# A change to a kernel

A Trainium2 kernel in raw Bass. Each change is traced through the code before it is run; then its result is given, and at the end why.

## The inputs

From the reference program:

~~~python
kernel_name = 'mk_xattn_seq_d4_seqx_r8_913f70'
~~~

The reference program's inputs, by name, type and shape:

~~~text
x: float32 [4, 512, 128]
ctx_2048: float32 [4, 77, 256]
mask_S_fk1: float32 [512]
mask_S_fk0: float32 [512]
L0_xattn_Wq: float32 [128, 1024]
L0_xattn_Wk: float32 [256, 1024]
L0_xattn_Wv: float32 [256, 1024]
L0_xattn_Wo: float32 [1024, 128]
L0_xattn_bo: float32 [128]
L0_xattn_token_indices_A: int32 [2]
L0_xattn_token_indices_B: int32 [2]
L1_xattn_wq: float32 [128, 128]
L1_xattn_wk: float32 [256, 32]
L1_xattn_wv: float32 [256, 32]
L1_xattn_wo: float32 [128, 128]
L1_xattn_norm_w: float32 [128]
L2_xattn_Wq: float32 [128, 1024]
L2_xattn_Wk: float32 [256, 1024]
L2_xattn_Wv: float32 [256, 1024]
L2_xattn_Wo: float32 [1024, 128]
L2_xattn_bo: float32 [128]
L2_xattn_token_indices_A: int32 [2]
L2_xattn_token_indices_B: int32 [2]
L3_xattn_Wq: float32 [128, 1024]
L3_xattn_Wk: float32 [256, 1024]
L3_xattn_Wv: float32 [256, 1024]
L3_xattn_Wo: float32 [1024, 128]
L3_xattn_bo: float32 [128]
L3_xattn_token_indices_A: int32 [2]
L3_xattn_token_indices_B: int32 [2]
~~~

## The kernel

This version passes the check below.

~~~python
from contextlib import ExitStack
import concourse.bass as bass
from concourse import mybir
F32 = mybir.dt.float32
F32R = mybir.dt.float32r
I32 = mybir.dt.int32
ALU = mybir.AluOpType
ACT = mybir.ActivationFunctionType
AX = mybir.AxisListType
LAYERS = 4
BATCH, SEQ, C = 4, 512, 128
KEYS, CTX = 77, 256
HEADS, HDIM = 16, 64
INNER = HEADS * HDIM
P = 128
TILES = BATCH * SEQ // P
TPB = SEQ // P
HK = HEADS * KEYS
BK = BATCH * KEYS
CHUNKS = [(c * P, min(P, HK - c * P)) for c in range((HK + P - 1) // P)]
QUADS = [CHUNKS[0:4], CHUNKS[4:8], CHUNKS[8:10]]
NQ = len(QUADS)
HPB = 4
HALF = 2 * HPB
OUT_PARTS = [(0, 3), (3, 6), (6, 8), (8, 10)]
KC = CTX // P
PAIRS = INNER // P
SUPPRESS = 20.0
RING = 3
MARKED = 4
N_WDMA = 7
N_CONST = 9
NORM_W, SCALE, MEAN, EPS, BO = range(5)
TURN_BANK, OUT_BANK = 4, 7
def core_steps(tiles):
    for s in tiles:
        if s >= 8 and s % TPB == 0:
            yield "residual", s // TPB - 2
        if s + 2 < TILES:
            yield "scores", s + 2
        if s + 1 < TILES:
            yield "softmax", s + 1
        if s >= TPB:
            yield "output", s - TPB
        yield "turn", s
        if s >= 8 and s % TPB == 1:
            yield "split", s // TPB - 2
START = [("scores", 0), ("vw", 0), ("vw", 1), ("scores", 1), ("softmax", 0), ("vw", 2), ("vw", 3)]
PREP = ([("turn_w", 0), ("kv", 0), ("kv", 1)]
        + [x for c in range(PAIRS) for x in ([("kv", c + 1)] if 1 <= c < PAIRS - 1 else []) + [("m", c)]]
        + [("w", c) for c in range(PAIRS)] + [("norm", 0)])
ATTEND = START + list(core_steps(range(TILES)))
SCHEDULE = (START + list(core_steps(range(14))) + PREP[0:1] + list(core_steps([14])) + PREP[1:3]
            + list(core_steps([15])) + PREP[3:4] + [("residual", 2), ("output", 12)] + PREP[4:6]
            + [("split", 2), ("output", 13)] + PREP[6:8] + [("output", 14)] + PREP[8:10] + [("output", 15)]
            + PREP[10:12] + [("residual", 3), ("split", 3)] + PREP[12:])
LAST = (ATTEND + [("residual", 2), ("output", 12), ("output", 13), ("final", 0), ("output", 14), ("final", 1),
                  ("output", 15), ("final", 2), ("residual", 3), ("final", 3)])
def build(nc, x, ctx, wq, wk, wv, wo, small, idx, masks, ident, key, keys, before, upto, out):
    with ExitStack() as stack:
        def sb(name, shape, dt=F32):
            return stack.enter_context(nc.sbuf_tensor(name, shape, dt))
        def sem(name):
            return stack.enter_context(nc.semaphore(name))
        ps = stack.enter_context(nc.psum_tensor("ps", [P, 8, 512], F32))
        ident_sb = sb("ident_sb", [P, P])
        x_sb = sb("x_sb", [P, TILES, C])
        xsq = x_sb[:].rearrange("p (b j) c -> p b (j c)", b=BATCH)
        xT = sb("xT", [P, BATCH, SEQ])
        xT_hi = sb("xT_hi", [P, BATCH, SEQ], F32R)
        xT_lo = sb("xT_lo", [P, BATCH, SEQ], F32R)
        ones = sb("ones", [P, 1])
        halfs = sb("halfs", [P, TILES])
        msum = sb("msum", [P, TILES])
        inv = sb("inv", [P, TILES])
        small_sb = sb("small_sb", [P, LAYERS, 5])
        rowscale = sb("rowscale", [P, LAYERS])
        ctx_sb = sb("ctx_sb", [KEYS, BATCH, CTX])
        ctxT = sb("ctxT", [P, KC, BK])
        wq_sb = sb("wq_sb", [P, INNER])
        wk_sb = sb("wk_sb", [P, KC, INNER])
        wv_sb = sb("wv_sb", [P, KC, INNER])
        wo_sb = sb("wo_sb", [P, PAIRS, C])
        wqT = sb("wqT", [P, PAIRS, C])
        kT = sb("kT", [P, 2, BK])
        m_hi = sb("m_hi", [P, BATCH, HEADS, KEYS], F32R)
        m_lo = sb("m_lo", [P, BATCH, HEADS, KEYS], F32R)
        vwT = sb("vwT", [P, BATCH, HEADS, KEYS])
        vw = sb("vw", [P, BATCH, len(CHUNKS), C])
        vT = vw[:, 0:2].rearrange("p b c n -> p (b c n)")[:, 0:PAIRS * BK].rearrange("p (c n) -> p c n", n=BK)
        prob = sb("prob", [P, RING, HK])
        mx = sb("mx", [P, RING, HEADS])
        tot = sb("tot", [P, RING, HEADS])
        rec = sb("rec", [P, RING, HEADS])
        pT = sb("pT", [P, 2, len(CHUNKS), SEQ])
        mask_sb = sb("mask_sb", [P, 2, TPB])
        side_bias = sb("side_bias", [P, 2, TPB])
        in_place = sb("in_place", [P, LAYERS, 2, MARKED])
        bias_a = sb("bias_a", [P, TPB, MARKED])
        bias = sb("bias", [P, TPB, MARKED])
        key_sb = sb("key_sb", [KEYS, 2])
        idx_sb = sb("idx_sb", [KEYS, LAYERS, 4], I32)
        idx_f = sb("idx_f", [KEYS, LAYERS, 4])
        hit = sb("hit", [KEYS, 2, LAYERS, 4])
        in_b = sb("in_b", [KEYS, LAYERS])
        not_b = sb("not_b", [KEYS, LAYERS])
        in_a = sb("in_a", [KEYS, LAYERS])
        marked = sb("marked", [KEYS, LAYERS])
        plain = sb("plain", [KEYS, LAYERS])
        slot = sb("slot", [KEYS, 3, LAYERS])
        sides = pT[0:KEYS, 0, 0:2].rearrange("p a n -> p (a n)").rearrange("p (l s n) -> p l s n", l=LAYERS, s=2)
        keys_sb = pT[0:KEYS, 0, 2, 0:KEYS]
        before_sb = pT[0:KEYS, 0, 3, 0:KEYS]
        upto_sb = pT[0:KEYS, 0, 4, 0:KEYS]
        order = sb("order", [KEYS, LAYERS, KEYS])
        s_const = sem("s_const")
        s_x = sem("s_x")
        s_weights = sem("s_weights")
        s_stored = sem("s_stored")
        s_half = sem("s_half")
        s_setup = sem("s_setup")
        s_ready = sem("s_ready")
        s_marked = sem("s_marked")
        s_cum_mm = sem("s_cum_mm")
        s_order = sem("s_order")
        s_ind_mm = sem("s_ind_mm")
        s_ind = sem("s_ind")
        s_bias = sem("s_bias")
        s_biased = sem("s_biased")
        s_xT_mm, s_xT_act, s_xT_dve = sem("s_xT_mm"), sem("s_xT_act"), sem("s_xT_dve")
        s_xhi, s_xlo = sem("s_xhi"), sem("s_xlo")
        s_xsq = sem("s_xsq")
        s_norm_mm, s_msum, s_inv = sem("s_norm_mm"), sem("s_msum"), sem("s_inv")
        s_wqs = sem("s_wqs")
        s_wqT_mm, s_wqT_act, s_wqT_dve = sem("s_wqT_mm"), sem("s_wqT_act"), sem("s_wqT_dve")
        s_ctx_mm, s_ctx_act, s_ctx_dve = sem("s_ctx_mm"), sem("s_ctx_act"), sem("s_ctx_dve")
        s_k_mm, s_k = sem("s_k_mm"), sem("s_k")
        s_v_mm, s_v = sem("s_v_mm"), sem("s_v")
        s_m_mm, s_mhi, s_mlo = sem("s_m_mm"), sem("s_mhi"), sem("s_mlo")
        s_w_mm, s_w_act, s_w_dve = sem("s_w_mm"), sem("s_w_act"), sem("s_w_dve")
        s_vw_mm, s_vw_act, s_vw_dve = sem("s_vw_mm"), sem("s_vw_act"), sem("s_vw_dve")
        s_scores = sem("s_scores")
        s_max = sem("s_max")
        s_shift = sem("s_shift")
        s_exp, s_sum, s_rec, s_prob = sem("s_exp"), sem("s_sum"), sem("s_rec"), sem("s_prob")
        s_pT_mm, s_pT = sem("s_pT_mm"), sem("s_pT")
        s_out = sem("s_out")
        s_resid = sem("s_resid")
        s_fin_mm, s_fin = sem("s_fin_mm"), sem("s_fin")
        x_dram = x.rearrange("b (t p) c -> p (b t) c", p=P)
        out_dram = out.rearrange("b (t p) c -> p (b t) c", p=P)
        block = stack.enter_context(nc.Block())
        def by_head(ap):
            return ap.rearrange("p (h k) -> p h k", k=KEYS)
        def by_batch(bank):
            return bank[:, 0:BK].rearrange("p (b k) -> p b k", k=KEYS)
        def half_banks(h):
            return ps[:, 2 * h:2 * h + 2, 0:HPB * KEYS].rearrange("p a (h k) -> p a h k", k=KEYS)
        def walk(schedule, l, does):
            for step, n in schedule:
                if step in does:
                    does[step](l + 1 if step in ("turn_w", "kv", "m", "w", "norm") else l, n)
        def run(engine, does):
            walk(PREP, -1, does)
            with engine.Fori(0, LAYERS - 1) as l:
                walk(SCHEDULE, l, does)
            walk(LAST, LAYERS - 1, does)
        def first(l):
            return isinstance(l, int) and l == 0
        @block.sync
        def _(sp):
            for b in range(BATCH):
                sp.dma_start(x_sb[:, TPB * b:TPB * (b + 1)], x_dram[:, TPB * b:TPB * (b + 1)]).then_inc(s_x, 16)
            for l in range(LAYERS):
                if l >= 1:
                    sp.wait_ge(s_wqs, l)
                    sp.wait_ge(s_w_mm, l * HEADS)
                sp.dma_start(wq_sb[:], wq[l]).then_inc(s_weights, 16)
                wk_l = wk[l].rearrange("(k p) n -> p k n", p=P)
                wv_l = wv[l].rearrange("(k p) n -> p k n", p=P)
                sp.dma_start(wk_sb[:, 0], wk_l[:, 0]).then_inc(s_weights, 16)
                sp.dma_start(wk_sb[:, 1], wk_l[:, 1]).then_inc(s_weights, 16)
                sp.dma_start(wv_sb[:, 0], wv_l[:, 0]).then_inc(s_weights, 16)
                sp.dma_start(wv_sb[:, 1], wv_l[:, 1]).then_inc(s_weights, 16)
                wo_l = wo[l].rearrange("(c p) n -> p c n", p=P)
                sp.dma_start(wo_sb[:, 0:4], wo_l[:, 0:4]).then_inc(s_weights, 16)
                sp.dma_start(wo_sb[:, 4:8], wo_l[:, 4:8]).then_inc(s_weights, 16)
            for b in range(BATCH):
                sp.wait_ge(s_fin, b + 1)
                sp.dma_start(out_dram[:, TPB * b:TPB * (b + 1)], x_sb[:, TPB * b:TPB * (b + 1)]).then_inc(s_stored, 16)
            sp.wait_ge(s_stored, 16 * BATCH)
        @block.tensor
        def _(pe):
            pe.wait_ge(s_const, 16 * N_CONST)
            pe.wait_ge(s_x, 16 * BATCH)
            for b in range(BATCH):
                for j in range(TPB):
                    mm = nc.tensor.transpose(ps[:, b, j * P:(j + 1) * P], x_sb[:, TPB * b + j], ident_sb[:])
                mm.then_inc(s_xT_mm, 1)
            pe.wait_ge(s_marked, 1)
            nc.tensor.matmul(ps[0:KEYS, 4, 0:LAYERS], before_sb, marked[:], start=True, stop=True)
            nc.tensor.matmul(ps[0:KEYS, 4, LAYERS:2 * LAYERS], upto_sb, marked[:],
                             start=True, stop=True).then_inc(s_cum_mm, 1)
            pe.wait_ge(s_order, 1)
            for l in range(LAYERS):
                for side in range(2):
                    at = (2 * l + side) * MARKED
                    mm = nc.tensor.matmul(ps[:, 5, at:at + MARKED], sides[:, l, side], order[:, l, 0:MARKED],
                                          start=True, stop=True)
            mm.then_inc(s_ind_mm, 1)
            def turn_w(l, _):
                pe.wait_ge(s_wqs, l + 1)
                if first(l):
                    pe.wait_ge(s_xT_act, 2)
                    pe.wait_ge(s_xT_dve, 2)
                else:
                    pe.wait_ge(s_shift, l * (2 * TILES) - 1)
                for half in range(2):
                    for i in range(4):
                        c = 4 * half + i
                        mm = nc.tensor.transpose(ps[:, half, i * P:(i + 1) * P], wq_sb[:, c * P:(c + 1) * P], ident_sb[:])
                    mm.then_inc(s_wqT_mm, 1)
                if not first(l):
                    pe.wait_ge(s_shift, l * (2 * TILES))
                for kc in range(KC):
                    for b in range(BATCH):
                        mm = nc.tensor.matmul(ps[:, 2 + kc, b * KEYS:(b + 1) * KEYS], ctx_sb[:, b, kc * P:(kc + 1) * P],
                                              order[:, l], start=True, stop=True)
                    mm.then_inc(s_ctx_mm, 1)
            def kv(l, c):
                if c == 0:
                    pe.wait_ge(s_weights, (l + 1) * (16 * N_WDMA))
                    pe.wait_ge(s_ctx_act, l + 1)
                    pe.wait_ge(s_ctx_dve, l + 1)
                    pe.wait_ge(s_wqT_act, l + 1)
                    pe.wait_ge(s_wqT_dve, l + 1)
                else:
                    pe.wait_ge(s_k, l * PAIRS + c)
                for kc in range(KC):
                    mm = nc.tensor.matmul(ps[:, 0, 0:BK], wk_sb[:, kc, c * P:(c + 1) * P], ctxT[:, kc],
                                          start=(kc == 0), stop=(kc == KC - 1))
                mm.then_inc(s_k_mm, 1)
                if c >= 1:
                    pe.wait_ge(s_v, l * PAIRS + c)
                for kc in range(KC):
                    mm = nc.tensor.matmul(ps[:, 1, 0:BK], wv_sb[:, kc, c * P:(c + 1) * P], ctxT[:, kc],
                                          start=(kc == 0), stop=(kc == KC - 1))
                mm.then_inc(s_v_mm, 1)
            def m(l, c):
                pe.wait_ge(s_k, l * PAIRS + (c + 1))
                for h in (2 * c, 2 * c + 1):
                    r = HDIM * (h % 2)
                    if h >= 2:
                        pe.wait_ge(s_mlo, l * HEADS + (h - 1))
                    nc.tensor.matmul(ps[:, 2 + h % 2, 0:BK], wqT[r:r + HDIM, c], kT[r:r + HDIM, c % 2],
                                     start=True, stop=True).then_inc(s_m_mm, 1)
            def w(l, c):
                if c == 0:
                    pe.wait_ge(s_v, l * PAIRS + PAIRS)
                for h in (2 * c, 2 * c + 1):
                    r = HDIM * (h % 2)
                    if h >= 2:
                        pe.wait_ge(s_w_act if h % 2 else s_w_dve, l * PAIRS + c)
                    if first(l) and h < 2:
                        pe.wait_ge(s_ind, 1)
                    nc.tensor.matmul(ps[:, 4 + h % 2, 0:BK], wo_sb[r:r + HDIM, c], vT[r:r + HDIM, c],
                                     start=True, stop=True).then_inc(s_w_mm, 1)
            def norm(l, _):
                pe.wait_ge(s_xsq, (l + 1) * BATCH)
                for t in range(TILES):
                    mm = nc.tensor.matmul(ps[:, OUT_BANK, t:t + 1], xsq[:, t // TPB, (t % TPB) * P:(t % TPB + 1) * P],
                                          ones[:], start=True, stop=True)
                mm.then_inc(s_norm_mm, 1)
            def vw_turn(l, b):
                if b == 0:
                    pe.wait_ge(s_w_act, l * PAIRS + PAIRS)
                    pe.wait_ge(s_w_dve, l * PAIRS + PAIRS)
                flat = vwT[:, b].rearrange("p h k -> p (h k)")
                for q, quad in enumerate(QUADS):
                    f = NQ * b + q
                    if f >= 3:
                        pe.wait_ge(s_vw_act if f % 2 else s_vw_dve, l * 6 + (f - 1) // 2)
                    for i, (at, n) in enumerate(quad):
                        mm = nc.tensor.transpose(ps[0:n, TURN_BANK + f % 3, i * P:(i + 1) * P], flat[:, at:at + n],
                                                 ident_sb[:])
                    mm.then_inc(s_vw_mm, 1)
            def scores(l, t):
                b, j = t // TPB, t % TPB
                if t == 0:
                    pe.wait_ge(s_mlo, l * HEADS + HEADS)
                    pe.wait_ge(s_v, l * PAIRS + PAIRS)
                if j == 0:
                    pe.wait_ge(s_xlo, l * BATCH + (b + 1))
                hi, lo = xT_hi[:, b, j * P:(j + 1) * P], xT_lo[:, b, j * P:(j + 1) * P]
                for half in range(2):
                    if t >= 1:
                        pe.wait_ge(s_shift, l * (2 * TILES) + (2 * t + half - 1))
                    for i in range(2):
                        n, h0 = 2 * half + i, HALF * half + HPB * i
                        bank = ps[:, n, 0:HPB * KEYS]
                        cols_hi = m_hi[:, b, h0:h0 + HPB].rearrange("p h k -> p (h k)")
                        cols_lo = m_lo[:, b, h0:h0 + HPB].rearrange("p h k -> p (h k)")
                        nc.tensor.matmul(bank, hi, cols_hi, start=True, stop=False)
                        nc.tensor.matmul(bank, hi, cols_lo, start=False, stop=False)
                        mm = nc.tensor.matmul(bank, lo, cols_hi, start=False, stop=True)
                    mm.then_inc(s_scores, 1)
            def turn(l, t):
                pe.wait_ge(s_prob, l * TILES + (t + 1))
                if t == 0:
                    pe.wait_ge(s_vw_act, l * 6 + 6)
                    pe.wait_ge(s_vw_dve, l * 6 + 6)
                for q, quad in enumerate(QUADS):
                    n = NQ * t + q
                    if t >= 1:
                        pe.wait_ge(s_pT, l * (NQ * TILES) + (n - 2))
                    for i, (at, rows) in enumerate(quad):
                        mm = nc.tensor.transpose(ps[0:rows, TURN_BANK + q, i * P:(i + 1) * P],
                                                 prob[:, t % RING, at:at + rows], ident_sb[:])
                    mm.then_inc(s_pT_mm, 1)
            def output(l, part):
                b = part // TPB
                if part % TPB == 0:
                    pe.wait_ge(s_pT, l * (NQ * TILES) + NQ * TPB * (b + 1))
                    if b == 0:
                        pe.wait_ge(s_msum, l + 1)
                    else:
                        pe.wait_ge(s_resid, l * BATCH + b)
                for c in range(*OUT_PARTS[part % TPB]):
                    rows = CHUNKS[c][1]
                    mm = nc.tensor.matmul(ps[:, OUT_BANK], vw[0:rows, b, c], pT[0:rows, b % 2, c],
                                          start=(c == 0), stop=(c == len(CHUNKS) - 1))
                if part % TPB == TPB - 1:
                    mm.then_inc(s_out, 1)
            def final(l, b):
                pe.wait_ge(s_resid, LAYERS * BATCH - BATCH + b + 1)
                pe.wait_ge(s_shift, LAYERS * 2 * TILES)
                for j in range(TPB):
                    mm = nc.tensor.transpose(ps[:, b, j * P:(j + 1) * P], xT[:, b, j * P:(j + 1) * P], ident_sb[:])
                mm.then_inc(s_fin_mm, 1)
            run(pe, {"turn_w": turn_w, "kv": kv, "m": m, "w": w, "norm": norm, "vw": vw_turn,
                     "scores": scores, "turn": turn, "output": output, "final": final})
        @block.scalar
        def _(act):
            for dst, src in ((idx_sb[:], idx), (key_sb[:], key), (keys_sb, keys), (ident_sb[:], ident),
                             (small_sb[:], small), (before_sb, before), (upto_sb, upto),
                             (ctx_sb[:], ctx.rearrange("b k d -> k b d")), (mask_sb[:], masks)):
                act.dma_start(dst, src).then_inc(s_const, 16)
            for b in (0, 2):
                act.wait_ge(s_xT_mm, b + 1)
                nc.scalar.copy(xT[:, b], ps[:, b]).then_inc(s_xT_act, 1)
            def split(l, b):
                act.wait_ge(s_resid, l * BATCH + (b + 1))
                nc.scalar.copy(xT_hi[:, b], xT[:, b]).then_inc(s_xhi, 1)
            for b in range(BATCH):
                act.wait_ge(s_xT_dve if b % 2 else s_xT_act, b // 2 + 1)
                nc.scalar.copy(xT_hi[:, b], xT[:, b]).then_inc(s_xhi, 1)
            def turn_w(l, _):
                act.wait_ge(s_wqT_mm, l * 2 + 1)
                nc.scalar.copy(wqT[:, 0:4].rearrange("p c n -> p (c n)"), ps[:, 0]).then_inc(s_wqT_act, 1)
                act.wait_ge(s_ctx_mm, l * 2 + 1)
                nc.scalar.copy(ctxT[:, 0], ps[:, 2, 0:BK]).then_inc(s_ctx_act, 1)
            def kv(l, c):
                act.wait_ge(s_k_mm, l * PAIRS + (c + 1))
                if c >= 2:
                    act.wait_ge(s_m_mm, l * HEADS + 2 * (c - 1))
                nc.scalar.copy(kT[:, c % 2], ps[:, 0, 0:BK]).then_inc(s_k, 1)
            def m(l, c):
                for h in (2 * c, 2 * c + 1):
                    act.wait_ge(s_m_mm, l * HEADS + (h + 1))
                    nc.scalar.copy(m_hi[:, :, h], by_batch(ps[:, 2 + h % 2])).then_inc(s_mhi, 1)
            def w(l, c):
                h = 2 * c + 1
                act.wait_ge(s_w_mm, l * HEADS + (h + 1))
                nc.scalar.copy(vwT[:, :, h], by_batch(ps[:, 5])).then_inc(s_w_act, 1)
            def keep_vw(l, b):
                for f in range(NQ * b, NQ * b + NQ):
                    if f % 2 == 0:
                        act.wait_ge(s_vw_mm, l * (NQ * BATCH) + (f + 1))
                        copy_quad(nc.scalar.copy, vw[:, b], f % NQ, ps[:, TURN_BANK + f % 3]).then_inc(s_vw_act, 1)
            def exp(l, t):
                if t == 0:
                    act.wait_ge(s_inv, l + 1)
                act.wait_ge(s_shift, l * (2 * TILES) + 2 * (t + 1))
                nc.scalar.activation(prob[:, t % RING], prob[:, t % RING], ACT.Exp, scale=inv[:, t:t + 1]
                                     ).then_inc(s_exp, 1)
            def keep_pT(l, t):
                b, j = t // TPB, t % TPB
                if j == 0 and b >= 2:
                    act.wait_ge(s_out, l * BATCH + (b - 1))
                if t == 0 and not first(l):
                    act.wait_ge(s_out, l * BATCH)
                for q in range(NQ):
                    n = NQ * t + q
                    act.wait_ge(s_pT_mm, l * (NQ * TILES) + (n + 1))
                    copy_quad(nc.scalar.copy, pT[:, b % 2, :, j * P:(j + 1) * P], q, ps[:, TURN_BANK + q]
                              ).then_inc(s_pT, 1)
            def final(l, b):
                if b % 2 == 0:
                    act.wait_ge(s_fin_mm, b + 1)
                    if b:
                        act.wait_ge(s_fin, b)
                    nc.scalar.copy(x_sb[:, TPB * b:TPB * (b + 1)].rearrange("p t c -> p (t c)"), ps[:, b]).then_inc(s_fin, 1)
            run(act, {"turn_w": turn_w, "kv": kv, "m": m, "w": w, "vw": keep_vw, "softmax": exp, "turn": keep_pT,
                      "split": split, "final": final})
        @block.vector
        def _(dve):
            done = [0]
            def chain(ins):
                done[0] += 1
                ins.then_inc(s_setup, 1)
                dve.wait_ge(s_setup, done[0])
            dve.wait_ge(s_const, 16 * N_CONST)
            chain(nc.vector.tensor_copy(idx_f[:], idx_sb[:]))
            for w in range(2):
                last = nc.vector.tensor_scalar(hit[:, w], idx_f[:], key_sb[:, w:w + 1], None, ALU.is_equal)
            chain(last)
            chain(nc.vector.tensor_tensor(hit[:, 0], hit[:, 0], hit[:, 1], ALU.max))
            nc.vector.tensor_tensor(in_b[:], hit[:, 0, :, 2], hit[:, 0, :, 3], ALU.max)
            chain(nc.vector.tensor_tensor(in_a[:], hit[:, 0, :, 0], hit[:, 0, :, 1], ALU.max))
            chain(nc.vector.tensor_scalar(not_b[:], in_b[:], -1.0, 1.0, ALU.mult, ALU.add))
            chain(nc.vector.tensor_tensor(in_a[:], in_a[:], not_b[:], ALU.mult))
            nc.vector.tensor_tensor(marked[:], in_a[:], in_b[:], ALU.add).then_inc(s_marked, 1)
            dve.wait_ge(s_marked, 1)
            chain(nc.vector.tensor_scalar(plain[:], marked[:], -1.0, 1.0, ALU.mult, ALU.add))
            nc.vector.tensor_copy(sides[:, :, 0], in_a[:].unsqueeze(2).to_broadcast([KEYS, LAYERS, P]))
            nc.vector.tensor_copy(sides[:, :, 1], in_b[:].unsqueeze(2).to_broadcast([KEYS, LAYERS, P]))
            dve.wait_ge(s_cum_mm, 1)
            nc.vector.tensor_tensor(slot[:, 0], ps[0:KEYS, 4, 0:LAYERS], marked[:], ALU.mult)
            chain(nc.vector.scalar_tensor_tensor(slot[:, 1], ps[0:KEYS, 4, LAYERS:2 * LAYERS], key_sb[:, 0:1], plain[:],
                                                 ALU.add, ALU.mult))
            chain(nc.vector.tensor_tensor(slot[:, 2], slot[:, 0], slot[:, 1], ALU.add))
            for l in range(LAYERS):
                last = nc.vector.tensor_scalar(order[:, l], keys_sb, slot[:, 2, l:l + 1], None, ALU.is_equal)
            last.then_inc(s_order, 1)
            nc.vector.tensor_tensor(rowscale[:], small_sb[:, :, NORM_W], small_sb[:, :, SCALE], ALU.mult).then_inc(s_ready, 1)
            for b in (1, 3):
                dve.wait_ge(s_xT_mm, b + 1)
                nc.vector.tensor_copy(xT[:, b], ps[:, b]).then_inc(s_xT_dve, 1)
            chain(nc.vector.tensor_scalar(side_bias[:], mask_sb[:], 1.0, SUPPRESS, ALU.subtract, ALU.mult))
            dve.wait_ge(s_ind_mm, 1)
            nc.vector.tensor_copy(in_place[:].rearrange("p l s j -> p (l s j)"), ps[:, 5, 0:LAYERS * 2 * MARKED]
                                  ).then_inc(s_ind, 1)
            dve.wait_ge(s_ind, 1)
            def token_bias(l):
                wide = [P, TPB, MARKED]
                for side, to in ((0, bias_a), (1, bias)):
                    last = nc.vector.tensor_tensor(to[:], side_bias[:, side].unsqueeze(2).to_broadcast(wide),
                                                   in_place[:, bass.ds(l, 1), side].to_broadcast(wide), ALU.mult)
                last.then_inc(s_bias, 1)
                dve.wait_ge(s_bias, l * 2 + 1)
                nc.vector.tensor_tensor(bias[:], bias[:], bias_a[:], ALU.add).then_inc(s_bias, 1)
            def scale_wq(l):
                dve.wait_ge(s_weights, (l + 1) * (16 * N_WDMA))
                nc.vector.tensor_scalar(wq_sb[:], wq_sb[:], rowscale[:, bass.ds(l, 1)], None, ALU.mult).then_inc(s_wqs, 1)
            def turn_w(l, _):
                scale_wq(l)
                dve.wait_ge(s_wqT_mm, l * 2 + 2)
                nc.vector.tensor_copy(wqT[:, 4:8].rearrange("p c n -> p (c n)"), ps[:, 1]).then_inc(s_wqT_dve, 1)
                dve.wait_ge(s_ctx_mm, l * 2 + 2)
                nc.vector.tensor_copy(ctxT[:, 1], ps[:, 3, 0:BK]).then_inc(s_ctx_dve, 1)
            def kv(l, c):
                dve.wait_ge(s_v_mm, l * PAIRS + (c + 1))
                nc.vector.tensor_copy(vT[:, c], ps[:, 1, 0:BK]).then_inc(s_v, 1)
            def m(l, c):
                for h in (2 * c, 2 * c + 1):
                    dve.wait_ge(s_mhi, l * HEADS + (h + 1))
                    nc.vector.tensor_tensor(m_lo[:, :, h], by_batch(ps[:, 2 + h % 2]), m_hi[:, :, h].bitcast(F32),
                                            ALU.subtract).then_inc(s_mlo, 1)
            def w(l, c):
                h = 2 * c
                dve.wait_ge(s_w_mm, l * HEADS + (h + 1))
                nc.vector.tensor_copy(vwT[:, :, h], by_batch(ps[:, 4])).then_inc(s_w_dve, 1)
            def norm(l, _):
                dve.wait_ge(s_norm_mm, l + 1)
                nc.vector.tensor_scalar(msum[:], ps[:, OUT_BANK, 0:TILES], small_sb[:, bass.ds(l, 1), MEAN],
                                        small_sb[:, bass.ds(l, 1), EPS], ALU.mult, ALU.add).then_inc(s_msum, 1)
                token_bias(l)
            def keep_vw(l, b):
                for f in range(NQ * b, NQ * b + NQ):
                    if f % 2:
                        dve.wait_ge(s_vw_mm, l * (NQ * BATCH) + (f + 1))
                        copy_quad(nc.vector.tensor_copy, vw[:, b], f % NQ, ps[:, TURN_BANK + f % 3]).then_inc(s_vw_dve, 1)
            def shift(l, t):
                at = l * (2 * TILES) + 2 * t
                wide = [P, 2, HPB]
                own_max = [mx[:, t % RING, HALF * half:HALF * (half + 1)].rearrange("p (a h) -> p a h", a=2)
                           for half in range(2)]
                if t == 0:
                    dve.wait_ge(s_bias, l * 2 + 2)
                for half in range(2):
                    dve.wait_ge(s_scores, at + (half + 1))
                    places = half_banks(half)[:, :, :, 0:MARKED]
                    nc.vector.tensor_tensor(places, places,
                                            bias[:, t % TPB].unsqueeze(1).unsqueeze(1).to_broadcast(wide + [MARKED]),
                                            ALU.add).then_inc(s_biased, 1)
                for half in range(2):
                    dve.wait_ge(s_biased, at + (half + 1))
                    nc.vector.tensor_reduce(own_max[half], half_banks(half), AX.X, ALU.max).then_inc(s_max, 1)
                if t >= RING:
                    dve.wait_ge(s_pT_mm, l * (NQ * TILES) + NQ * (t - RING + 1))
                for half in range(2):
                    dve.wait_ge(s_max, at + (half + 1))
                    to = prob[:, t % RING, HALF * KEYS * half:HALF * KEYS * (half + 1)]
                    nc.vector.tensor_tensor(to.rearrange("p (a h k) -> p a h k", a=2, k=KEYS), half_banks(half),
                                            own_max[half].unsqueeze(3).to_broadcast(wide + [KEYS]),
                                            ALU.subtract).then_inc(s_shift, 1)
            def denominators(l, t):
                dve.wait_ge(s_exp, l * TILES + (t + 1))
                nc.vector.tensor_reduce(tot[:, t % RING], by_head(prob[:, t % RING]), AX.X, ALU.add).then_inc(s_sum, 1)
                dve.wait_ge(s_sum, l * TILES + (t + 1))
                nc.vector.reciprocal(rec[:, t % RING], tot[:, t % RING]).then_inc(s_rec, 1)
            def residual(l, b):
                dve.wait_ge(s_out, l * BATCH + (b + 1))
                nc.vector.scalar_tensor_tensor(xT[:, b], ps[:, OUT_BANK], small_sb[:, bass.ds(l, 1), BO], xT[:, b],
                                               ALU.add, ALU.add).then_inc(s_resid, 1)
            def final(l, b):
                if b % 2:
                    dve.wait_ge(s_fin_mm, b + 1)
                    dve.wait_ge(s_fin, b)
                    nc.vector.tensor_copy(x_sb[:, TPB * b:TPB * (b + 1)].rearrange("p t c -> p (t c)"), ps[:, b]
                                          ).then_inc(s_fin, 1)
            run(dve, {"turn_w": turn_w, "kv": kv, "m": m, "w": w, "norm": norm, "vw": keep_vw, "scores": shift,
                      "softmax": denominators, "residual": residual, "final": final})
        @block.gpsimd
        def _(pool):
            nc.gpsimd.memset(ones[:], 1.0)
            nc.gpsimd.memset(halfs[:], -0.5).then_inc(s_half, 1)
            pool.wait_ge(s_half, 1)
            def halve_and_square(b):
                nc.gpsimd.tensor_tensor(xT_lo[:, b], xT[:, b], xT_hi[:, b].bitcast(F32), ALU.subtract).then_inc(s_xlo, 1)
                nc.gpsimd.tensor_tensor(xsq[:, b], xT[:, b], xT[:, b], ALU.mult).then_inc(s_xsq, 1)
            for b in range(BATCH):
                pool.wait_ge(s_xhi, b + 1)
                halve_and_square(b)
            def split(l, b):
                pool.wait_ge(s_xhi, (l + 1) * BATCH + (b + 1))
                halve_and_square(b)
            def norm(l, _):
                pool.wait_ge(s_msum, l + 1)
                nc.gpsimd.tensor_tensor(inv[:], msum[:], halfs[:], ALU.pow).then_inc(s_inv, 1)
            def normalise(l, t):
                pool.wait_ge(s_rec, l * TILES + (t + 1))
                nc.gpsimd.tensor_tensor(by_head(prob[:, t % RING]), by_head(prob[:, t % RING]),
                                        rec[:, t % RING].unsqueeze(2).to_broadcast([P, HEADS, KEYS]),
                                        ALU.mult).then_inc(s_prob, 1)
            run(pool, {"softmax": normalise, "split": split, "norm": norm})
def copy_quad(copy, dst, q, bank):
    full = [c for c in range(4 * q, min(4 * q + 4, len(CHUNKS))) if CHUNKS[c][1] == P]
    last = copy(dst[:, full[0]:full[-1] + 1], bank[:, 0:len(full) * P].rearrange("p (c n) -> p c n", n=P))
    for c in range(4 * q + len(full), min(4 * q + 4, len(CHUNKS))):
        rows, at = CHUNKS[c][1], (c - 4 * q) * P
        last = copy(dst[0:rows, c], bank[0:rows, at:at + P])
    return last
def lay_out(inputs):
    import numpy as np
    def heads64(w, axis):
        shape = list(w.shape)
        shape[axis:axis + 1] = [HEADS, HDIM]
        full = np.zeros(shape, w.dtype)
        small = list(w.shape)
        small[axis:axis + 1] = [HEADS, w.shape[axis] // HEADS]
        at = [slice(None)] * len(shape)
        at[axis + 1] = slice(0, w.shape[axis] // HEADS)
        full[tuple(at)] = w.reshape(small)
        shape = list(w.shape)
        shape[axis] = INNER
        return full.reshape(shape)
    def repeated(w):
        kv = 4
        d = w.shape[1] // kv
        return np.repeat(w.reshape(w.shape[0], kv, d), HEADS // kv, axis=1).reshape(w.shape[0], HEADS * d)
    big = ("L0_xattn_", "L2_xattn_", "L3_xattn_")
    a = {k: np.asarray(v) for k, v in inputs.items()}
    def stack(name, one):
        return np.stack([a[big[0] + name], one, a[big[1] + name], a[big[2] + name]])
    d = {"x": a["x"], "ctx": a["ctx_2048"]}
    d["wq"] = stack("Wq", heads64(a["L1_xattn_wq"], 1))
    d["wk"] = stack("Wk", heads64(repeated(a["L1_xattn_wk"]), 1))
    d["wv"] = stack("Wv", heads64(repeated(a["L1_xattn_wv"]), 1))
    d["wo"] = stack("Wo", heads64(a["L1_xattn_wo"], 0))
    zeros, ones = np.zeros((C,), np.float32), np.ones((C,), np.float32)
    plain, normed = (HDIM ** -0.5, 0.0, 1.0), (8 ** -0.5, 1.0 / C, 1e-5)
    small = np.zeros((P, LAYERS, 5), np.float32)
    small[:, :, NORM_W] = np.stack([ones, a["L1_xattn_norm_w"], ones, ones], axis=1)
    small[:, :, SCALE:EPS + 1] = np.array([plain, normed, plain, plain], np.float32)
    small[:, :, BO] = stack("bo", zeros).T
    d["small"] = small
    none = np.full((2,), -1000, np.int32)
    rows = [np.concatenate([a[name + "token_indices_A"], a[name + "token_indices_B"]] if name else [none, none])
            for name in ("L0_xattn_", None, "L2_xattn_", "L3_xattn_")]
    d["idx"] = np.broadcast_to(np.stack(rows), (KEYS, LAYERS, 4))
    d["masks"] = np.stack([a["mask_S_fk1"], a["mask_S_fk0"]]).reshape(2, TPB, P).transpose(2, 0, 1)
    d["ident"] = np.eye(P, dtype=np.float32)
    at = np.arange(KEYS, dtype=np.float32)
    d["key"] = np.stack([at, at - KEYS], axis=1)
    d["keys"] = np.broadcast_to(at, (KEYS, KEYS))
    d["before"] = (at[:, None] < at[None, :]).astype(np.float32)
    d["upto"] = (at[:, None] >= at[None, :]).astype(np.float32)
    return d
def kernel(**inputs):
    import numpy as np
    import concourse.bacc as bacc
    from concourse.bass_utils import run_bass_kernel_spmd
    nc = bacc.Bacc("TRN2", target_bir_lowering=False, num_devices=1)
    arrays, aps = {}, {}
    for name, value in lay_out(inputs).items():
        value = np.ascontiguousarray(value)
        arrays[f"in_{name}"] = value
        aps[name] = nc.dram_tensor(f"in_{name}", value.shape, mybir.dt.from_np(value.dtype), kind="ExternalInput").ap()
    out = nc.dram_tensor("out_x", (BATCH, SEQ, C), F32, kind="ExternalOutput").ap()
    build(nc, out=out, **aps)
    result = run_bass_kernel_spmd(nc, [arrays], core_ids=[0])
    return result.results[0]["out_x"]
~~~

## The check

Each version is built for the chip and then run in the instruction-level simulator with its race detector on. The run must end, and the outputs must be finite and agree with the reference within bounds. A version can fail by a data race, a semaphore race, a deadlock, NaN or inf, wrong values, a read of memory that it has not written, or a refusal by the build. The simulator fills memory that was never written with NaN and refuses most reads of bytes that still belong to an earlier tile. The race detector takes semaphore waits and drains, with what follows from them, as order. Queue order serves between TensorE's matmuls and transposes, except in the row-tile case below; on another engine it does not order a compute instruction's write after an earlier compute instruction's read, whatever the distance. It also counts as data races, when nothing orders them, two engines on one PSUM bank and 32-partition quadrant, reads included; two matmuls from different row tiles of one tiling mode into one bank and quadrant; and two Pool instructions in which different Q7 cores both read or both write the same 16 partitions, the cores being counted from each operand's start partition. A wait on an engine's compute instruction covers its earlier compute instructions. Most reads of SBUF or PSUM bytes last written under another tensor's name are refused, padding included.

## Change 1, to the kernel above

~~~diff
--- before.py
+++ after.py
@@ -26,36 +26,40 @@
 KC = CTX // P
 PAIRS = INNER // P
 SUPPRESS = 20.0
-RING = 3
+RING = 4
 MARKED = 4
 N_WDMA = 7
 N_CONST = 9
 NORM_W, SCALE, MEAN, EPS, BO = range(5)
 TURN_BANK, OUT_BANK = 4, 7
-def core_steps(tiles):
-    for s in tiles:
-        if s >= 8 and s % TPB == 0:
-            yield "residual", s // TPB - 2
-        if s + 2 < TILES:
-            yield "scores", s + 2
-        if s + 1 < TILES:
-            yield "softmax", s + 1
-        if s >= TPB:
-            yield "output", s - TPB
-        yield "turn", s
-        if s >= 8 and s % TPB == 1:
-            yield "split", s // TPB - 2
-START = [("scores", 0), ("vw", 0), ("vw", 1), ("scores", 1), ("softmax", 0), ("vw", 2), ("vw", 3)]
-PREP = ([("turn_w", 0), ("kv", 0), ("kv", 1)]
-        + [x for c in range(PAIRS) for x in ([("kv", c + 1)] if 1 <= c < PAIRS - 1 else []) + [("m", c)]]
-        + [("w", c) for c in range(PAIRS)] + [("norm", 0)])
-ATTEND = START + list(core_steps(range(TILES)))
-SCHEDULE = (START + list(core_steps(range(14))) + PREP[0:1] + list(core_steps([14])) + PREP[1:3]
-            + list(core_steps([15])) + PREP[3:4] + [("residual", 2), ("output", 12)] + PREP[4:6]
-            + [("split", 2), ("output", 13)] + PREP[6:8] + [("output", 14)] + PREP[8:10] + [("output", 15)]
-            + PREP[10:12] + [("residual", 3), ("split", 3)] + PREP[12:])
-LAST = (ATTEND + [("residual", 2), ("output", 12), ("output", 13), ("final", 0), ("output", 14), ("final", 1),
-                  ("output", 15), ("final", 2), ("residual", 3), ("final", 3)])
+def tile_step(s):
+    steps = [("residual", s // TPB - 2)] if s >= 8 and s % TPB == 0 else []
+    steps += [("scores", s + 3)] if s + 3 < TILES else []
+    steps += [("softmax", s + 2)] if s + 2 < TILES else []
+    steps += [("output", s - TPB)] if s >= TPB else []
+    steps += [("turn", s)]
+    steps += [("split", s // TPB - 2)] if s >= 8 and s % TPB == 1 else []
+    return steps
+def now(*steps):
+    return [(step, n, 0) for step, n in steps]
+def ahead(*steps):
+    return [(step, n, 1) for step, n in steps]
+REST = ahead(("norm", 0), ("scores", 0), ("w", 0), ("w", 1), ("w", 2), ("scores", 1), ("w", 3), ("w", 4), ("softmax", 0),
+             ("w", 5), ("w", 6), ("scores", 2), ("w", 7), ("vw", 0), ("softmax", 1), ("vw", 1), ("vw", 2), ("vw", 3))
+FIRST = (ahead(("scale", 0), ("turn_w", 0), ("kv", 0), ("kv", 1))
+         + [x for c in range(PAIRS) for x in (ahead(("kv", c + 1)) if 1 <= c < PAIRS - 1 else []) + ahead(("m", c))]
+         + REST)
+LAYER = (
+    [x for s in range(13) for x in now(*tile_step(s)) + (ahead(("scale", 0)) if s == 10 else [])]
+    + now(("output", 9)) + ahead(("turn_w", 0)) + now(("softmax", 15), ("turn", 13)) + ahead(("kv", 0))
+    + now(("output", 10), ("turn", 14)) + ahead(("kv", 1)) + now(("output", 11), ("turn", 15))
+    + ahead(("m", 0), ("kv", 2)) + now(("residual", 2), ("output", 12)) + ahead(("m", 1), ("kv", 3))
+    + now(("split", 2), ("output", 13)) + ahead(("m", 2), ("kv", 4)) + now(("output", 14))
+    + ahead(("m", 3), ("kv", 5)) + now(("output", 15)) + ahead(("m", 4), ("kv", 6))
+    + now(("residual", 3), ("split", 3)) + ahead(("m", 5), ("kv", 7), ("m", 6), ("m", 7)) + REST)
+LAST = [x for s in range(TILES) for x in now(*tile_step(s))] + now(
+    ("residual", 2), ("output", 12), ("output", 13), ("final", 0), ("output", 14), ("final", 1),
+    ("output", 15), ("final", 2), ("residual", 3), ("final", 3))
 def build(nc, x, ctx, wq, wk, wv, wo, small, idx, masks, ident, key, keys, before, upto, out):
     with ExitStack() as stack:
         def sb(name, shape, dt=F32):
@@ -82,10 +86,10 @@
         wv_sb = sb("wv_sb", [P, KC, INNER])
         wo_sb = sb("wo_sb", [P, PAIRS, C])
         wqT = sb("wqT", [P, PAIRS, C])
-        kT = sb("kT", [P, 2, BK])
         m_hi = sb("m_hi", [P, BATCH, HEADS, KEYS], F32R)
         m_lo = sb("m_lo", [P, BATCH, HEADS, KEYS], F32R)
         vwT = sb("vwT", [P, BATCH, HEADS, KEYS])
+        kT = vwT[:, 0:2].rearrange("p b h k -> p (b h k)").rearrange("p (c n) -> p c n", n=BK)
         vw = sb("vw", [P, BATCH, len(CHUNKS), C])
         vT = vw[:, 0:2].rearrange("p b c n -> p (b c n)")[:, 0:PAIRS * BK].rearrange("p (c n) -> p c n", n=BK)
         prob = sb("prob", [P, RING, HK])
@@ -93,25 +97,37 @@
         tot = sb("tot", [P, RING, HEADS])
         rec = sb("rec", [P, RING, HEADS])
         pT = sb("pT", [P, 2, len(CHUNKS), SEQ])
+        used = [0]
+        def scratch(*shape):
+            size = 1
+            for n in shape:
+                size *= n
+            at = used[0]
+            used[0] += size
+            flat = pT[0:KEYS, 1].rearrange("p c n -> p (c n)")[:, at:at + size]
+            if len(shape) == 1:
+                return flat
+            names = "abc"[:len(shape)]
+            return flat.rearrange(f"p ({' '.join(names)}) -> p {' '.join(names)}", **dict(zip(names, shape)))
         mask_sb = sb("mask_sb", [P, 2, TPB])
         side_bias = sb("side_bias", [P, 2, TPB])
         in_place = sb("in_place", [P, LAYERS, 2, MARKED])
         bias_a = sb("bias_a", [P, TPB, MARKED])
         bias = sb("bias", [P, TPB, MARKED])
-        key_sb = sb("key_sb", [KEYS, 2])
+        key_sb = scratch(2)
         idx_sb = sb("idx_sb", [KEYS, LAYERS, 4], I32)
-        idx_f = sb("idx_f", [KEYS, LAYERS, 4])
-        hit = sb("hit", [KEYS, 2, LAYERS, 4])
-        in_b = sb("in_b", [KEYS, LAYERS])
-        not_b = sb("not_b", [KEYS, LAYERS])
-        in_a = sb("in_a", [KEYS, LAYERS])
-        marked = sb("marked", [KEYS, LAYERS])
-        plain = sb("plain", [KEYS, LAYERS])
-        slot = sb("slot", [KEYS, 3, LAYERS])
-        sides = pT[0:KEYS, 0, 0:2].rearrange("p a n -> p (a n)").rearrange("p (l s n) -> p l s n", l=LAYERS, s=2)
-        keys_sb = pT[0:KEYS, 0, 2, 0:KEYS]
-        before_sb = pT[0:KEYS, 0, 3, 0:KEYS]
-        upto_sb = pT[0:KEYS, 0, 4, 0:KEYS]
+        idx_f = scratch(LAYERS, 4)
+        hit = scratch(2, LAYERS, 4)
+        in_b = scratch(LAYERS)
+        not_b = scratch(LAYERS)
+        in_a = scratch(LAYERS)
+        marked = scratch(LAYERS)
+        plain = scratch(LAYERS)
+        slot = scratch(3, LAYERS)
+        sides = scratch(LAYERS, 2, P)
+        keys_sb = scratch(KEYS)
+        before_sb = scratch(KEYS)
+        upto_sb = scratch(KEYS)
         order = sb("order", [KEYS, LAYERS, KEYS])
         s_const = sem("s_const")
         s_x = sem("s_x")
@@ -157,13 +173,13 @@
         def half_banks(h):
             return ps[:, 2 * h:2 * h + 2, 0:HPB * KEYS].rearrange("p a (h k) -> p a h k", k=KEYS)
         def walk(schedule, l, does):
-            for step, n in schedule:
+            for step, n, later in schedule:
                 if step in does:
-                    does[step](l + 1 if step in ("turn_w", "kv", "m", "w", "norm") else l, n)
+                    does[step](l + later, n)
         def run(engine, does):
-            walk(PREP, -1, does)
+            walk(FIRST, -1, does)
             with engine.Fori(0, LAYERS - 1) as l:
-                walk(SCHEDULE, l, does)
+                walk(LAYER, l, does)
             walk(LAST, LAYERS - 1, does)
         def first(l):
             return isinstance(l, int) and l == 0
@@ -198,8 +214,8 @@
                     mm = nc.tensor.transpose(ps[:, b, j * P:(j + 1) * P], x_sb[:, TPB * b + j], ident_sb[:])
                 mm.then_inc(s_xT_mm, 1)
             pe.wait_ge(s_marked, 1)
-            nc.tensor.matmul(ps[0:KEYS, 4, 0:LAYERS], before_sb, marked[:], start=True, stop=True)
-            nc.tensor.matmul(ps[0:KEYS, 4, LAYERS:2 * LAYERS], upto_sb, marked[:],
+            nc.tensor.matmul(ps[0:KEYS, 4, 0:LAYERS], before_sb, marked, start=True, stop=True)
+            nc.tensor.matmul(ps[0:KEYS, 4, LAYERS:2 * LAYERS], upto_sb, marked,
                              start=True, stop=True).then_inc(s_cum_mm, 1)
             pe.wait_ge(s_order, 1)
             for l in range(LAYERS):
@@ -252,7 +268,7 @@
                     r = HDIM * (h % 2)
                     if h >= 2:
                         pe.wait_ge(s_mlo, l * HEADS + (h - 1))
-                    nc.tensor.matmul(ps[:, 2 + h % 2, 0:BK], wqT[r:r + HDIM, c], kT[r:r + HDIM, c % 2],
+                    nc.tensor.matmul(ps[:, 2 + h % 2, 0:BK], wqT[r:r + HDIM, c], kT[r:r + HDIM, c],
                                      start=True, stop=True).then_inc(s_m_mm, 1)
             def w(l, c):
                 if c == 0:
@@ -341,7 +357,7 @@
                      "scores": scores, "turn": turn, "output": output, "final": final})
         @block.scalar
         def _(act):
-            for dst, src in ((idx_sb[:], idx), (key_sb[:], key), (keys_sb, keys), (ident_sb[:], ident),
+            for dst, src in ((idx_sb[:], idx), (key_sb, key), (keys_sb, keys), (ident_sb[:], ident),
                              (small_sb[:], small), (before_sb, before), (upto_sb, upto),
                              (ctx_sb[:], ctx.rearrange("b k d -> k b d")), (mask_sb[:], masks)):
                 act.dma_start(dst, src).then_inc(s_const, 16)
@@ -361,9 +377,7 @@
                 nc.scalar.copy(ctxT[:, 0], ps[:, 2, 0:BK]).then_inc(s_ctx_act, 1)
             def kv(l, c):
                 act.wait_ge(s_k_mm, l * PAIRS + (c + 1))
-                if c >= 2:
-                    act.wait_ge(s_m_mm, l * HEADS + 2 * (c - 1))
-                nc.scalar.copy(kT[:, c % 2], ps[:, 0, 0:BK]).then_inc(s_k, 1)
+                nc.scalar.copy(kT[:, c], ps[:, 0, 0:BK]).then_inc(s_k, 1)
             def m(l, c):
                 for h in (2 * c, 2 * c + 1):
                     act.wait_ge(s_m_mm, l * HEADS + (h + 1))
@@ -410,23 +424,23 @@
                 ins.then_inc(s_setup, 1)
                 dve.wait_ge(s_setup, done[0])
             dve.wait_ge(s_const, 16 * N_CONST)
-            chain(nc.vector.tensor_copy(idx_f[:], idx_sb[:]))
+            chain(nc.vector.tensor_copy(idx_f, idx_sb[:]))
             for w in range(2):
-                last = nc.vector.tensor_scalar(hit[:, w], idx_f[:], key_sb[:, w:w + 1], None, ALU.is_equal)
+                last = nc.vector.tensor_scalar(hit[:, w], idx_f, key_sb[:, w:w + 1], None, ALU.is_equal)
             chain(last)
             chain(nc.vector.tensor_tensor(hit[:, 0], hit[:, 0], hit[:, 1], ALU.max))
-            nc.vector.tensor_tensor(in_b[:], hit[:, 0, :, 2], hit[:, 0, :, 3], ALU.max)
-            chain(nc.vector.tensor_tensor(in_a[:], hit[:, 0, :, 0], hit[:, 0, :, 1], ALU.max))
-            chain(nc.vector.tensor_scalar(not_b[:], in_b[:], -1.0, 1.0, ALU.mult, ALU.add))
-            chain(nc.vector.tensor_tensor(in_a[:], in_a[:], not_b[:], ALU.mult))
-            nc.vector.tensor_tensor(marked[:], in_a[:], in_b[:], ALU.add).then_inc(s_marked, 1)
+            nc.vector.tensor_tensor(in_b, hit[:, 0, :, 2], hit[:, 0, :, 3], ALU.max)
+            chain(nc.vector.tensor_tensor(in_a, hit[:, 0, :, 0], hit[:, 0, :, 1], ALU.max))
+            chain(nc.vector.tensor_scalar(not_b, in_b, -1.0, 1.0, ALU.mult, ALU.add))
+            chain(nc.vector.tensor_tensor(in_a, in_a, not_b, ALU.mult))
+            nc.vector.tensor_tensor(marked, in_a, in_b, ALU.add).then_inc(s_marked, 1)
             dve.wait_ge(s_marked, 1)
-            chain(nc.vector.tensor_scalar(plain[:], marked[:], -1.0, 1.0, ALU.mult, ALU.add))
-            nc.vector.tensor_copy(sides[:, :, 0], in_a[:].unsqueeze(2).to_broadcast([KEYS, LAYERS, P]))
-            nc.vector.tensor_copy(sides[:, :, 1], in_b[:].unsqueeze(2).to_broadcast([KEYS, LAYERS, P]))
+            chain(nc.vector.tensor_scalar(plain, marked, -1.0, 1.0, ALU.mult, ALU.add))
+            nc.vector.tensor_copy(sides[:, :, 0], in_a.unsqueeze(2).to_broadcast([KEYS, LAYERS, P]))
+            nc.vector.tensor_copy(sides[:, :, 1], in_b.unsqueeze(2).to_broadcast([KEYS, LAYERS, P]))
             dve.wait_ge(s_cum_mm, 1)
-            nc.vector.tensor_tensor(slot[:, 0], ps[0:KEYS, 4, 0:LAYERS], marked[:], ALU.mult)
-            chain(nc.vector.scalar_tensor_tensor(slot[:, 1], ps[0:KEYS, 4, LAYERS:2 * LAYERS], key_sb[:, 0:1], plain[:],
+            nc.vector.tensor_tensor(slot[:, 0], ps[0:KEYS, 4, 0:LAYERS], marked, ALU.mult)
+            chain(nc.vector.scalar_tensor_tensor(slot[:, 1], ps[0:KEYS, 4, LAYERS:2 * LAYERS], key_sb[:, 0:1], plain,
                                                  ALU.add, ALU.mult))
             chain(nc.vector.tensor_tensor(slot[:, 2], slot[:, 0], slot[:, 1], ALU.add))
             for l in range(LAYERS):
@@ -449,11 +463,10 @@
                 last.then_inc(s_bias, 1)
                 dve.wait_ge(s_bias, l * 2 + 1)
                 nc.vector.tensor_tensor(bias[:], bias[:], bias_a[:], ALU.add).then_inc(s_bias, 1)
-            def scale_wq(l):
+            def scale_wq(l, _):
                 dve.wait_ge(s_weights, (l + 1) * (16 * N_WDMA))
                 nc.vector.tensor_scalar(wq_sb[:], wq_sb[:], rowscale[:, bass.ds(l, 1)], None, ALU.mult).then_inc(s_wqs, 1)
             def turn_w(l, _):
-                scale_wq(l)
                 dve.wait_ge(s_wqT_mm, l * 2 + 2)
                 nc.vector.tensor_copy(wqT[:, 4:8].rearrange("p c n -> p (c n)"), ps[:, 1]).then_inc(s_wqT_dve, 1)
                 dve.wait_ge(s_ctx_mm, l * 2 + 2)
@@ -519,7 +532,7 @@
                     dve.wait_ge(s_fin, b)
                     nc.vector.tensor_copy(x_sb[:, TPB * b:TPB * (b + 1)].rearrange("p t c -> p (t c)"), ps[:, b]
                                           ).then_inc(s_fin, 1)
-            run(dve, {"turn_w": turn_w, "kv": kv, "m": m, "w": w, "norm": norm, "vw": keep_vw, "scores": shift,
+            run(dve, {"scale": scale_wq, "turn_w": turn_w, "kv": kv, "m": m, "w": w, "norm": norm, "vw": keep_vw, "scores": shift,
                       "softmax": denominators, "residual": residual, "final": final})
         @block.gpsimd
         def _(pool):
~~~

### Trace

1. Hunks, in order.
- RING goes from 3 to 4, so `prob`, `mx`, `tot` and `rec` have four slots.
- `core_steps`, `PREP` and `SCHEDULE` become `tile_step`, `FIRST`, `REST` and `LAYER`. Scores run three tiles ahead, softmax two, and `w`/`vw` mix with scores 0 to 2.
- `kT` becomes a view of `vwT[:, 0:2]` with eight slots.
- Small setup tensors move into `scratch` areas of `pT[0:KEYS, 1]`.
- `walk` takes a per-step `later` flag, and `run` uses `FIRST` and `LAYER`.
- `[:]` is dropped on the scratch APs.
- `m` reads `kT[..., c]`. ACT `kv` loses its `s_m_mm` wait.
- DVE `scale_wq` becomes its own step `scale`.

2. Space in bytes per partition, with the small tensors grouped:
- ident 512; x_sb, xT, xT_hi and xT_lo 32768: 33280.
- ones, halfs, msum, inv, small and rowscale 292: 33572.
- ctx 4096, ctxT 2464, wq 4096, wk and wv 16384, wo 4096, wqT 4096: 68804.
- m_hi, m_lo and vwT 59136: 127940. vw 20480: 148420. prob 4 x 4928 = 19712: 168132.
- mx, tot and rec 768; pT 40960; masks, biases, in_place and idx 384; order 1232: 211476.
The Trainium skill's SBUF page gives about 208 KiB usable, which is 212992. About 1.5 KB remain, and rounding the few small tensors to 32 bytes costs under 100. It fits.

3. Does the scratch area stay in bounds and alive? The elements are 2 + 16 + 32 + 5*4 + 12 + 1024 + 3*77 = 1337, against 5120 in `pT[:, 1]`. All are fp32 at partition 0. The first overwrite is `keep_pT(0, 4)`, which waits on `s_pT_mm`. PE reaches turn 4 after its setup matmuls and after `s_prob`, which descends from DVE instructions later than all setup reads. Each area is a view of the single tensor `pT`, so names agree, and each is written by DMA or DVE before its first read.

4. `kT` over `vwT`: 2*16*77 = 2464 elements = 8*308, an exact fit. ACT writes slot c after `s_k_mm`, and that PE matmul follows the previous layer's `vw` transposes, the last readers of `vwT`. Each slot is written once per layer, so the removed `s_m_mm` wait guarded a reuse that is gone. The `w` copies that overwrite it wait on `s_w_mm`, issued on PE after `m(7)`. Closed for both ACT and DVE.

5. Is the four-slot ring guarded? At s = 1, shift(4) waits for `s_pT_mm` >= 3*(4-4+1) = 3, turn 0, which precedes. At s = 12, shift(15) waits for 36, turns 0 to 11. At a layer start shift(0) waits only on `s_scores`, but PE issued turn(15) earlier, so that wait covers it. `tot` and `rec` follow the same chain.

6. PSUM in `REST`: scores use banks 0 to 3, `w` 4 and 5, `norm` 7. Scores(0) waits for all of `s_mlo` and `s_v`; `m(7)` waited for all of `s_k`, so banks 0 to 3 are drained. `w(0)` writes bank 4 after `output(12)` has waited for `s_pT` = 48(l+1), so ACT's reads are over. In the first pass `s_order` and `s_ind` cover banks 4 and 5. `vw` still waits for both `w` counts.

7. `scale` at s = 10: DVE waits for 112*(l+2) on `s_weights`. SP's reload needs `s_wqs` = l+1 and `s_w_mm` = 16(l+1), both reached in the previous pass. PE's `turn_w` waits for `s_wqs` later. No cycle here. `turn_w` follows scores(15), issued at s = 12, so its `s_shift` waits can be met.

8. Does `LAYER` contain every step of every tile? `for s in range(13)` covers s = 0 to 12, and 13 to 15 are written out.
- scores: 3 to 15 from s = 0..12.
- softmax: 2 to 14, then `("softmax", 15)`.
- output: 0 to 8, then 9 to 15 by hand.
- turn: 0 to 12, then 13, 14, 15.
- residual: 0 at s = 8, 1 at s = 12, then 2 and 3.
- split: `if s >= 8 and s % TPB == 1` holds at s = 9 (split 0) and at s = 13 (split 1). The loop stops at 12. The hand-written part has `("output", 9)`, `("softmax", 15), ("turn", 13)`, and later `("split", 2)` and `("split", 3)`. There is no `("split", 1)`. The old `core_steps(range(14))` had it.

9. Does a later step supply the missing increments? ACT's `split` is the only incrementer of `s_xhi` in the loop, and Pool's `split` the only one of `s_xlo` and `s_xsq`. After setup all three stand at 4. Loop pass l = 0:
- ACT: split(0) takes `s_xhi` to 5, split(2) to 6, split(3) to 7.
- Pool: split(0) waits for 4 + 1 = 5, passes, and `s_xsq` = 5. Split(2) waits for 4 + 3 = 7, met only after ACT's split(3), then `s_xsq` = 6. Split(3) waits for 4 + 4 = 8, but `s_xhi` is 7. Pool stops.

10. What does PE do? After `m(7)`, `norm` runs with l = 1 and executes `pe.wait_ge(s_xsq, (l + 1) * BATCH)`, that is 8, while `s_xsq` is 6. PE stops before scores(0) of layer 1. DVE `norm` waits for `s_norm_mm` >= 2 and ACT `w(0)` for `s_w_mm` >= 18, which is 16 now. An eighth `s_xhi` would need ACT's split(0) of the next pass, behind that wait and behind `s_resid` >= 5, both of which need PE. Nothing can advance.

11. Could a race show earlier, in `FIRST` or pass 0? ACT's split(2) and split(3) wait on `s_resid`, whose chain through `output` on PE follows all the layer's scores, so writing `xT_hi` is ordered. Pool's late split(2) writes `xT_lo` and `xsq` after the same chain. `inv` and `bias` are rewritten only in `norm`, which is never reached for layer 1. No unordered pair found.

12. Ranking: the missing `("split", 1, 0)` is certain on every schedule and halts the first pass of the loop, before any stale `xT_hi[:, 1]` could reach the scores and give wrong values. The space sum is tight but fits. The forecast is a hang: PE at `s_xsq` >= 8 and Pool at `s_xhi` >= 8.

Verdict before the run: it deadlocks (chance of passing: 3 in 100).

### Result

The version deadlocked.

~~~text
DeadlockException: Deadlock detected!
simulate(): machine quiescent with 47 timeline(s) still parked — deadlock:
  core 0 I-1215: parked on SemWait { wait: SyncWait { sync_type: semaphore, id: 119, ant_name: Some("s_xsq"), wait_mode: sem_ge_reg, wait_value: None, wait_reg: Some("PE_tmp_1212") }, receive_overhead_ns: 29 }
  core 0 I-2377: parked on SemWait { wait: SyncWait { sync_type: semaphore, id: 137, ant_name: Some("s_w_mm"), wait_mode: sem_ge_reg, wait_value: None, wait_reg: Some("Activation_tmp_2284") }, receive_overhead_ns: 8 }
[cut]
~~~

## Trying a fix

Steps 8 to 10 found it: the message parks PE on `s_xsq` and Activation on `s_w_mm`; the rest is cut. `LAYER` needs `("split", 1)` after `("turn", 13)`. `LAST` misplaces it too: behind `("softmax", 15)`, Pool's `xsq` write is unordered against `final(1)` writing `x_sb`.

~~~diff
--- before.py
+++ after.py
@@ -52,5 +52,5 @@
 LAYER = (
     [x for s in range(13) for x in now(*tile_step(s)) + (ahead(("scale", 0)) if s == 10 else [])]
-    + now(("output", 9)) + ahead(("turn_w", 0)) + now(("softmax", 15), ("turn", 13)) + ahead(("kv", 0))
+    + now(("output", 9)) + ahead(("turn_w", 0)) + now(("softmax", 15), ("turn", 13), ("split", 1)) + ahead(("kv", 0))
     + now(("output", 10), ("turn", 14)) + ahead(("kv", 1)) + now(("output", 11), ("turn", 15))
     + ahead(("m", 0), ("kv", 2)) + now(("residual", 2), ("output", 12)) + ahead(("m", 1), ("kv", 3))
@@ -58,5 +58,5 @@
     + ahead(("m", 3), ("kv", 5)) + now(("output", 15)) + ahead(("m", 4), ("kv", 6))
     + now(("residual", 3), ("split", 3)) + ahead(("m", 5), ("kv", 7), ("m", 6), ("m", 7)) + REST)
-LAST = [x for s in range(TILES) for x in now(*tile_step(s))] + now(
+LAST = [x for s in range(TILES) for x in now(*tile_step(s)) if x[0] != "split"] + now(
     ("residual", 2), ("output", 12), ("output", 13), ("final", 0), ("output", 14), ("final", 1),
     ("output", 15), ("final", 2), ("residual", 3), ("final", 3))
~~~

Each pass now adds four to `s_xhi`, `s_xlo` and `s_xsq`, so `norm` can run; `residual(1)` at s = 12 precedes the new step. `LAST` needs no splits, since no later layer reads their results, and without them no Pool write meets `final` in `x_sb`. No wait there uses their counts. The main risk is an ordering fault in `REST` or the shared `kT` and `vwT` bytes that the hang hid; a recount of those chains found none. Chance of passing: 87 in 100.

The patched version passed the check.

The run shows that the hang is gone and that nothing behind it fails the check; the patched version was not run on a chip. The patch cures the fault and keeps all that the change set out to do. The filter on `LAST` gives up only work with no reader. No run tested it alone, so its need rests on the code. Yielding `split` before `softmax` in `tile_step` would order that write instead.

## Why change 1 failed

The deciding rule comes from the code: the waits count four splits per layer, and before the change `SCHEDULE` supplied them all: `core_steps(range(14))` gave splits 0 and 1, and splits 2 and 3 were written out. A chip would hang too, because the semaphore waits cannot be met.

The second fault is read from the code, and no run printed it. Two engines that write the same bytes need an order between them, made here by a chain of waits. The old order put split(1) at s = 13 and `normalise` of tile 15 at s = 14. That `normalise` increments `s_prob`, for which PE waits in `turn(15)` before all the `final` steps, and a wait on it covers Pool's earlier write. With softmax one tile further ahead, split(1) becomes Pool's last work, and nothing waits for it. `final(1)` waits only on `s_fin_mm` and `s_fin`, and neither descends from that write. Split(0) at s = 9 still has later `normalise` steps behind it. Leaving the splits out of `LAST` removes the write.

The trace in hindsight. The forecast was right. Step 8 decided it by listing which s values yield each step, and steps 9 and 10 followed the counts to the parked waits. The message confirms the PE and ACT parks; Pool's own park is not among the printed lines. The closures on the ring, the `kT` view, the scratch area and the space in steps 2 to 7 are supported by the patched version passing with those parts unchanged. Step 5 says that shift(0) waits only on `s_scores`; it also waits on `s_bias`, `s_biased` and `s_max`, which DVE itself increments, and the closure holds all the same. Step 11 looked for races only in `FIRST` and pass 0; the unordered write lay in `LAST`, behind the deadlock, where the failing run could not show it.

To carry over. When a generated schedule is shortened and its tail is written out by hand, enumerate every conditional step of the dropped iterations. Then check that each semaphore still gets the full per-layer count that the waits multiply by the layer number. Where steps are moved ahead, check also which later step's wait used to cover the ones left behind.
